# Expert-phase software pipeline on the tensor and scalar engines rewritten around one shared per-tile step

A Trainium2 kernel in raw Bass, reviewed for correctness before it was run.

## The reference

~~~python
import numpy as np
import jax
import jax.numpy as jnp
def _softmax(x, axis=-1):
    return jax.nn.softmax(x, axis=axis)
def _gelu(x):
    return jax.nn.gelu(x, approximate=True)
def _silu(x):
    return jax.nn.silu(x)
def _sigmoid(x):
    return jax.nn.sigmoid(x)
def _layernorm(x, axis=-1, eps=1e-05):
    m = jnp.mean(x, axis=axis, keepdims=True)
    v = jnp.var(x, axis=axis, keepdims=True)
    return (x - m) / jnp.sqrt(v + eps)
def _scatter_add(tgt, idx, src, axis=0):
    return tgt.at[idx].add(src)
def _segment_sum(src, seg, n):
    return jax.ops.segment_sum(src, seg, n)
kernel_name = 'mk_adaln_d1_jaxref_r8_78a280'
def setup_inputs(seed: int=0):
    np.random.seed(seed)
    _w = jnp.asarray
    def _L0_attn_setup():
        import jax, jax.numpy as jnp
        import numpy as np
        B, T, C = (8, 512, 128)
        def _wkv(w_decay, u_first, k, v):
            w = -jnp.exp(w_decay)
            u = u_first
            kt = jnp.transpose(k, (1, 0, 2))
            vt = jnp.transpose(v, (1, 0, 2))
            a0 = jnp.zeros((k.shape[0], k.shape[2]), dtype=k.dtype)
            b0 = jnp.zeros_like(a0)
            p0 = jnp.full_like(a0, -1e+38)
            def step(carry, kv):
                a, b, p = carry
                k_t, v_t = kv
                q = jnp.maximum(p, u + k_t)
                e1 = jnp.exp(p - q)
                e2 = jnp.exp(u + k_t - q)
                y = (e1 * a + e2 * v_t) / (e1 * b + e2)
                q2 = jnp.maximum(p + w, k_t)
                f1 = jnp.exp(p + w - q2)
                f2 = jnp.exp(k_t - q2)
                return ((f1 * a + f2 * v_t, f1 * b + f2, q2), y)
            _, y = jax.lax.scan(step, (a0, b0, p0), (kt, vt))
            return jnp.transpose(y, (1, 0, 2))
        key = jax.random.key(seed)
        ks = jax.random.split(key, 5)
        scales = (jnp.arange(C, dtype=jnp.float32) / C).reshape(1, 1, C)
        return {'x': jax.random.normal(ks[0], (B, T, C), dtype=jnp.float32), 'time_decay': scales, 'time_first': scales, 'time_mix_k': scales, 'time_mix_v': scales, 'time_mix_r': scales, 'Wk': jax.random.normal(ks[1], (C, C), dtype=jnp.float32) / np.sqrt(C), 'Wv': jax.random.normal(ks[2], (C, C), dtype=jnp.float32) / np.sqrt(C), 'Wr': jax.random.normal(ks[3], (C, C), dtype=jnp.float32) / np.sqrt(C), 'Wo': jax.random.normal(ks[4], (C, C), dtype=jnp.float32) / np.sqrt(C)}
    _L0_attn_in = _L0_attn_setup()
    def _L0_ffn_setup():
        import jax, jax.numpy as jnp
        import numpy as np
        JITTER_EPS = 0.01
        def phi_routing(logits, jitter_eps=JITTER_EPS):
            m, sel = jax.lax.top_k(logits, 2)
            T, E = logits.shape
            m1 = m[:, :1]
            factor1 = jnp.maximum(jnp.abs(logits), m1)
            mask1 = (m1 - logits) / factor1 > 2.0 * jitter_eps
            p1 = jax.nn.softmax(jnp.where(mask1, -jnp.inf, logits), axis=-1)
            mult1 = jnp.take_along_axis(p1, sel[:, :1], axis=-1)
            m2 = m[:, 1:2]
            factor2 = jnp.maximum(jnp.abs(logits), m2)
            mask2 = (m2 - logits) / factor2 > 2.0 * jitter_eps
            drop_top1 = jnp.arange(E)[None, :] == sel[:, :1]
            p2 = jax.nn.softmax(jnp.where(mask2 | drop_top1, -jnp.inf, logits), axis=-1)
            mult2 = jnp.take_along_axis(p2, sel[:, 1:2], axis=-1)
            return (jnp.concatenate([mult1, mult2], axis=-1), sel)
        key = jax.random.key(seed)
        k = jax.random.split(key, 5)
        B, S, H, F, E = (1, 64, 128, 512, 8)
        return {'hidden_states': jax.random.normal(k[0], (B, S, H), jnp.float32), 'gate_w': jax.random.normal(k[1], (E, H), jnp.float32) * 0.02, 'w1': jax.random.normal(k[2], (E, F, H), jnp.float32) * 0.02, 'w2': jax.random.normal(k[3], (E, H, F), jnp.float32) * 0.02, 'w3': jax.random.normal(k[4], (E, F, H), jnp.float32) * 0.02}
    _L0_ffn_in = _L0_ffn_setup()
    _L0_c = _w((lambda *s: np.random.randn(*s).astype(np.float32) * 0.05)(16, 128))
    _L0_wmod = _w((lambda *s: np.random.randn(*s).astype(np.float32) * 0.05)(128, 6 * 128) * 128 ** (-0.5))
    _d = {'L0_attn_x': _L0_attn_in['x'], 'L0_attn_time_decay': _L0_attn_in['time_decay'], 'L0_attn_time_first': _L0_attn_in['time_first'], 'L0_attn_time_mix_k': _L0_attn_in['time_mix_k'], 'L0_attn_time_mix_v': _L0_attn_in['time_mix_v'], 'L0_attn_time_mix_r': _L0_attn_in['time_mix_r'], 'L0_attn_Wk': _L0_attn_in['Wk'], 'L0_attn_Wv': _L0_attn_in['Wv'], 'L0_attn_Wr': _L0_attn_in['Wr'], 'L0_attn_Wo': _L0_attn_in['Wo'], 'L0_ffn_gate_w': _L0_ffn_in['gate_w'], 'L0_ffn_w1': _L0_ffn_in['w1'], 'L0_ffn_w2': _L0_ffn_in['w2'], 'L0_ffn_w3': _L0_ffn_in['w3'], 'L0_c': _L0_c, 'L0_wmod': _L0_wmod}
    _x0 = _d['L0_attn_x']
    _d['L0_attn_x'] = jax.random.normal(jax.random.fold_in(jax.random.key(seed), 1), (16, 256, 128), dtype=_x0.dtype)
    del _x0
    return _d
def reference(L0_attn_x, L0_attn_time_decay, L0_attn_time_first, L0_attn_time_mix_k, L0_attn_time_mix_v, L0_attn_time_mix_r, L0_attn_Wk, L0_attn_Wv, L0_attn_Wr, L0_attn_Wo, L0_ffn_gate_w, L0_ffn_w1, L0_ffn_w2, L0_ffn_w3, L0_c, L0_wmod):
    def _L0_attn_ref(x, time_decay, time_first, time_mix_k, time_mix_v, time_mix_r, Wk, Wv, Wr, Wo):
        import jax, jax.numpy as jnp
        import numpy as np
        B, T, C = (8, 512, 128)
        def _wkv(w_decay, u_first, k, v):
            w = -jnp.exp(w_decay)
            u = u_first
            kt = jnp.transpose(k, (1, 0, 2))
            vt = jnp.transpose(v, (1, 0, 2))
            a0 = jnp.zeros((k.shape[0], k.shape[2]), dtype=k.dtype)
            b0 = jnp.zeros_like(a0)
            p0 = jnp.full_like(a0, -1e+38)
            def step(carry, kv):
                a, b, p = carry
                k_t, v_t = kv
                q = jnp.maximum(p, u + k_t)
                e1 = jnp.exp(p - q)
                e2 = jnp.exp(u + k_t - q)
                y = (e1 * a + e2 * v_t) / (e1 * b + e2)
                q2 = jnp.maximum(p + w, k_t)
                f1 = jnp.exp(p + w - q2)
                f2 = jnp.exp(k_t - q2)
                return ((f1 * a + f2 * v_t, f1 * b + f2, q2), y)
            _, y = jax.lax.scan(step, (a0, b0, p0), (kt, vt))
            return jnp.transpose(y, (1, 0, 2))
        x_prev = jnp.pad(x, ((0, 0), (1, 0), (0, 0)))[:, :-1]
        xk = x_prev + time_mix_k * (x - x_prev)
        xv = x_prev + time_mix_v * (x - x_prev)
        xr = x_prev + time_mix_r * (x - x_prev)
        k = jnp.einsum('btc,dc->btd', xk, Wk)
        v = jnp.einsum('btc,dc->btd', xv, Wv)
        sr = jax.nn.sigmoid(jnp.einsum('btc,dc->btd', xr, Wr))
        wkv = _wkv(time_decay.reshape(-1), time_first.reshape(-1), k, v)
        return jnp.einsum('btc,dc->btd', sr * wkv, Wo)
    def _L0_ffn_ref(hidden_states, gate_w, w1, w2, w3):
        import jax, jax.numpy as jnp
        import numpy as np
        JITTER_EPS = 0.01
        def phi_routing(logits, jitter_eps=JITTER_EPS):
            m, sel = jax.lax.top_k(logits, 2)
            T, E = logits.shape
            m1 = m[:, :1]
            factor1 = jnp.maximum(jnp.abs(logits), m1)
            mask1 = (m1 - logits) / factor1 > 2.0 * jitter_eps
            p1 = jax.nn.softmax(jnp.where(mask1, -jnp.inf, logits), axis=-1)
            mult1 = jnp.take_along_axis(p1, sel[:, :1], axis=-1)
            m2 = m[:, 1:2]
            factor2 = jnp.maximum(jnp.abs(logits), m2)
            mask2 = (m2 - logits) / factor2 > 2.0 * jitter_eps
            drop_top1 = jnp.arange(E)[None, :] == sel[:, :1]
            p2 = jax.nn.softmax(jnp.where(mask2 | drop_top1, -jnp.inf, logits), axis=-1)
            mult2 = jnp.take_along_axis(p2, sel[:, 1:2], axis=-1)
            return (jnp.concatenate([mult1, mult2], axis=-1), sel)
        B, S, H = hidden_states.shape
        E = w1.shape[0]
        x = hidden_states.reshape(-1, H)
        logits = x @ gate_w.T
        routing_weights, selected = phi_routing(logits)
        T = x.shape[0]
        wte = jnp.zeros((T, E), x.dtype).at[jnp.arange(T)[:, None], selected].add(routing_weights)
        out = jnp.zeros_like(x)
        for e in range(E):
            h = jax.nn.silu(x @ w1[e].T) * (x @ w3[e].T)
            out = out + wte[:, e:e + 1] * (h @ w2[e].T)
        return out.reshape(B, S, H)
    x = L0_attn_x
    mod = (_silu(L0_c) @ L0_wmod).reshape(L0_c.shape[0], 6, 1, -1)
    sa, ca, ga, sb, cb, gb = (mod[:, 0], mod[:, 1], mod[:, 2], mod[:, 3], mod[:, 4], mod[:, 5])
    ga = (2 * (ga >= 0) - 1) * jnp.maximum(jnp.abs(ga), 0.25)
    gb = (2 * (gb >= 0) - 1) * jnp.maximum(jnp.abs(gb), 0.25)
    h = _layernorm(x, axis=-1) * (1 + ca) + sa
    x = x + ga * _L0_attn_ref(h, L0_attn_time_decay, L0_attn_time_first, L0_attn_time_mix_k, L0_attn_time_mix_v, L0_attn_time_mix_r, L0_attn_Wk, L0_attn_Wv, L0_attn_Wr, L0_attn_Wo)
    h = _layernorm(x, axis=-1) * (1 + cb) + sb
    x = x + gb * _L0_ffn_ref(h, L0_ffn_gate_w, L0_ffn_w1, L0_ffn_w2, L0_ffn_w3)
    return x
_drawn_inputs = setup_inputs
def setup_inputs(seed=0):
    import zlib
    import numpy as np
    out = dict(_drawn_inputs(seed))
    spreads = {}
    factors = {'L0_attn_time_decay': 6.445,
     'L0_attn_time_first': 6.385,
     'L0_attn_time_mix_k': 2.713,
     'L0_attn_time_mix_r': 3.431,
     'L0_ffn_gate_w': 8.0,
     'L0_ffn_w1': 8.0,
     'L0_ffn_w2': 8.0,
     'L0_ffn_w3': 8.0}
    for name, (base, spread) in spreads.items():
        noise = np.random.default_rng([zlib.crc32(name.encode()), seed]).standard_normal(out[name].shape)
        drawn = base * np.exp(spread * noise) if base else spread * noise
        out[name] = jnp.asarray(drawn.astype(out[name].dtype))
    for name, factor in factors.items():
        out[name] = (out[name] * factor).astype(out[name].dtype)
    return out
~~~

## The kernel before

This version passed the check below.

Parts that the change does not touch are left out, as marked.

~~~python
from contextlib import ExitStack
import concourse.bass as bass
from concourse import mybir
F32 = mybir.dt.float32
BF16 = mybir.dt.bfloat16
I32 = mybir.dt.int32
U32 = mybir.dt.uint32
ALU = mybir.AluOpType
ACT = mybir.ActivationFunctionType
AX_X = mybir.AxisListType.X
P = 128
B, T, C = 16, 256, 128
TOKENS = B * T
E, F = 8, 512
FB = F // P
CHUNK = 512
SEQS = CHUNK // T
TILES = CHUNK // P
NCH = TOKENS // CHUNK
PAIRT = 2 * TILES
REGION = TOKENS + P
DUMMY = E * REGION
ROW = C + 2
NT = 72
RING = 4
PAIR_DMAS = 16 * 2 * TILES
NEG = -1e38
DROP = -3e38
NOWHERE = 1 << 20
EPS = 1e-5
JITTER2 = 0.02
assert (2 * TOKENS + E * (P - 1)) // P <= NT and NT % RING == 0
def bc(ap, axis, n):
    u = ap.unsqueeze(axis)
# ... lines 35 to 37 left out
def block_program(nc, x_d, par_d, wproj_d, gatew_d, w1_d, w3_d, w2_d, cT_d, wmod_d, out_d):
    with ExitStack() as ctx:
        def sb(name, shape, dt=F32):
            return ctx.enter_context(nc.sbuf_tensor(name, shape, dt))
        sems = {}
        def S(name):
            if name not in sems:
                sems[name] = ctx.enter_context(nc.semaphore(name))
            return sems[name]
        rows_d = nc.dram_tensor("expert_rows", [DUMMY + P, ROW], F32, kind="Internal").ap()
        y_d = nc.dram_tensor("choice_rows", [2 * TOKENS, C], F32, kind="Internal").ap()
        gates_d = nc.dram_tensor("gate_scratch", [B, 2 * C], F32, kind="Internal").ap()
        bank = [ctx.enter_context(nc.psum_tensor(f"bank{i}", [P, 512], F32)) for i in range(8)]
# ... lines 51 to 123 left out
        LL = sb("LL", [P, 2, PAIRT, E])
# ... lines 125 to 154 left out
        plan = sb("plan", [P, 2])
        table = sb("table", [1, 2, NT], I32)
        X = [sb(f"X{i}", [P, ROW]) for i in range(RING)]
        xT = [sb(f"xT{i}", [P, P]) for i in range(2)]
# ... lines 159 to 171 left out
        def front(eng, step):
            step(0, 0)
            with eng.Fori(0, (NCH - 2) // 2, 1) as i:
                step(i * 2 + 1, 1)
                step(i * 2 + 2, 0)
# ... lines 177 to 179 left out
        def _(sp):
# ... lines 181 to 207 left out
            for b in range(RING):
                load_tile(b, b)
            with sp.Fori(1, NT // RING, 1) as i:
                for b in range(RING):
                    sp.wait_ge(S(f"y_landed{b}"), i * 16)
                    load_tile(i * RING + b, b)
            for b in range(RING):
                sp.wait_ge(S(f"y_landed{b}"), 16 * NT // RING)
            yv = y_d.rearrange("(g k p) c -> p g k c", g=2, p=P)
            for c in range(NCH):
# ... lines 218 to 227 left out
        def _(pool):
# ... lines 229 to 234 left out
            pool.affine_select(out=before[:], in_=before[:], compare_op=ALU.is_gt, fill=0.0, base=0,
                               pattern=[[1, P]], channel_multiplier=-1).then_inc(S("before_ready"), 1)
            fl = dict(allow_small_or_imprecise_dtypes=True)
            pool.iota(prio[:], [[-1, E]], base=E, channel_multiplier=0, **fl).then_inc(S("tables"), 1)
            pool.iota(ereg[:], [[REGION, E]], base=0, channel_multiplier=0, **fl).then_inc(S("tables"), 1)
# ... lines 240 to 267 left out
                            t = h * TILES + k
                            pool.indirect_dma_start(
                                rows_d, bass.IndirectOffsetOnAxis(ap=slot[:, g, t:t + 1].bitcast(U32), axis=0),
                                hrow[:, h, g, k, :], None).then_inc(S(f"rows_landed{h}"), 16)
            address(0)
            with pool.Fori(0, NCH // 2 - 1, 1) as q:
                scatter(q)
                for h in range(2):
                    pool.wait_ge(S(f"rows_landed{h}"), q * PAIR_DMAS + PAIR_DMAS)
                settle(pool)
                address(q + 1)
            scatter(NCH // 2 - 1)
            pool.wait_ge(S("pads_ready"), 1)
            for e in range(E):
                pool.indirect_dma_start(
                    rows_d, bass.IndirectOffsetOnAxis(ap=padidx[:, e:e + 1].bitcast(U32), axis=0),
                    padrow[:], None).then_inc(S("pads_landed"), 16)
            with pool.Fori(0, NT // RING, 1) as i:
                for b in range(RING):
                    pool.wait_ge(S("y_ready"), i * RING + (b + 1))
                    settle(pool)
                    pool.indirect_dma_start(
                        y_d, bass.IndirectOffsetOnAxis(ap=X[b][:, C:C + 1].bitcast(U32), axis=0), yy[b][:], None,
                        bounds_check=2 * TOKENS - 1, oob_is_err=False).then_inc(S(f"y_landed{b}"), 16)
        @block.tensor
        def _(pe):
            pe.wait_ge(S("cond_loaded"), 32)
            pe.wait_ge(S("csilu_ready"), 1)
            for n, j in enumerate((0, 1, 3, 4)):
                pe.matmul(pAttn[:, n * B:(n + 1) * B], wmod[:, j * C:(j + 1) * C], csilu[:], start=True, stop=True)
            for n, j in enumerate((2, 5)):
                m = pe.matmul(pBack[0:B, n * C:(n + 1) * C], csilu[:], wmod[:, j * C:(j + 1) * C],
                              start=True, stop=True)
            m.then_inc(S("mods_ready"), 1)
            pe.wait_ge(S("ident_ready"), 1)
            def turn1(c, first=False):
                pe.wait_ge(S("xn_ready"), c + 1)
                if not first:
                    pe.wait_ge(S("hT_ready"), c)
                for k in range(TILES):
                    m = pe.transpose(pXn[:, k * P:(k + 1) * P], xn[:, k, :], ident[:])
                m.then_inc(S("xnT_ready"), 1)
            def project(c, n, dst, done):
                pe.matmul(seq2(dst[:]), wnow[:, n, :], hT[:, :, 1:], start=True, stop=False)
                pe.matmul(seq2(dst[:]), wprev[:, n, :], hT[:, :, 0:T], start=False, stop=True).then_inc(S(done), 1)
            def proj_k(c, first=False):
                pe.wait_ge(S("hT_ready"), c + 1)
                if not first:
                    pe.wait_ge(S("z_ready"), c)
                project(c, 0, pK, "k_ready")
            def proj_v(c, first=False):
                if not first:
                    pe.wait_ge(S("vprods_ready"), c)
                project(c, 1, pV, "v_ready")
            def proj_r(c, first=False):
                if not first:
                    pe.wait_ge(S("garg_ready"), c)
                project(c, 2, pR, "r_ready")
            def step(c, parity):
                is0 = isinstance(c, int) and c == 0
                last = isinstance(c, int) and c >= NCH - 1
                ends = isinstance(c, int) and c == NCH
                if not last:
                    turn1(c + 1)
                if not is0:
                    pe.wait_ge(S("xn2_ready"), c)
                    for k in range(TILES):
                        m = pe.transpose(pXn2[:, k * P:(k + 1) * P], xn2[:, k, :], ident[:])
                    m.then_inc(S("xn2T_ready"), 1)
                if not last:
                    proj_k(c + 1)
                if not is0:
                    pe.wait_ge(S("h2T_ready"), c)
                    for k in range(TILES):
                        m = pe.matmul(pLogit[:, k * E:(k + 1) * E], h2T[:, k * P:(k + 1) * P], gatew[:],
                                      start=True, stop=True)
                    m.then_inc(S("logits_ready"), 1)
                    for k in range(TILES):
                        m = pe.transpose(pBack[:, k * P:(k + 1) * P], h2T[:, k * P:(k + 1) * P], ident[:])
                    m.then_inc(S("back_ready"), 1)
                if not last:
                    proj_v(c + 1)
                    proj_r(c + 1)
                if not ends:
                    pe.wait_ge(S("yT_ready"), c + 1)
                    for k in range(TILES):
                        m = pe.matmul(pAttn[:, k * P:(k + 1) * P], yT[:, k * P:(k + 1) * P],
                                      wog[:, bass.ds(c * SEQS + k // (TILES // SEQS), 1), :],
                                      start=True, stop=True)
                    m.then_inc(S("attn_ready"), 1)
                if parity == 0 and not is0:
                    q1 = c // 2 if isinstance(c, int) else step.pairs + 1
                    pe.wait_ge(S("hots_ready"), q1)
                    hv = hots[:].rearrange("p t e -> p (t e)")
                    pe.matmul(pRank, before[:], hv, start=True, stop=False)
                    for d in range(1, PAIRT):
                        m = pe.matmul(pRank[:, d * E:], ones[:], hv[:, 0:(PAIRT - d) * E],
                                      start=False, stop=d == PAIRT - 1)
                    for t in range(PAIRT):
                        m = pe.matmul(pCount, ones[:], hots[:, t, :], start=t == 0, stop=t == PAIRT - 1)
                    m.then_inc(S("ranks_ready"), 1)
            pe.wait_ge(S("proj_ready"), 1)
            turn1(0, first=True)
            proj_k(0, first=True)
            proj_v(0, first=True)
            proj_r(0, first=True)
            pe.wait_ge(S("gatew_loaded"), 16)
            pe.wait_ge(S("wog_ready"), 1)
            pe.wait_ge(S("before_ready"), 1)
            pe.wait_ge(S("ones_ready"), 1)
            step(0, 0)
            with pe.Fori(0, (NCH - 2) // 2, 1) as i:
                step.pairs = i
                step(i * 2 + 1, 1)
                step(i * 2 + 2, 0)
            step(NCH - 1, 1)
            step(NCH, 0)
            pe.wait_ge(S("plan_ready"), 1)
            for n in range(2):
                m = pe.transpose(pSmall[0:1, 256 + n * NT:256 + (n + 1) * NT], plan[0:NT, n:n + 1], ident[0:NT, 0:NT])
            m.then_inc(S("planT_ready"), 1)
            pe.wait_ge(S("table_ready"), 1)
            pe.wait_ge(S("experts_loaded"), 48)
            def turn_x(j, b, u, first=False):
                pe.wait_ge(S(f"tile_loaded{b}"), u)
                if not first:
                    pe.wait_ge(S("xT_ready"), j)
                pe.transpose(pXt[:, 0:P], X[b][:, 0:C], ident[:]).then_inc(S("tile_turned"), 1)
            def gate_up(j, b, first=False):
                off = pe.value_load(table[0:1, 1, bass.ds(j, 1)], min_val=0, max_val=(E - 1) * F)
                pe.wait_ge(S("xT_ready"), j + 1)
                if not first:
                    pe.wait_ge(S("h_ready"), j - 1)
                pe.matmul(pGate[b % 2][:], xT[b % 2][:], w1[:, bass.ds(off, F)], start=True, stop=True)\
                    .then_inc(S("gate_ready"), 1)
                pe.matmul(pUp[b % 2][:], xT[b % 2][:], w3[:, bass.ds(off, F)], start=True, stop=True)\
                    .then_inc(S("up_ready"), 1)
            def turn_h(j, b, first=False):
                pe.wait_ge(S("h_ready"), j + 1)
                if not first:
                    pe.wait_ge(S("hT_done"), j - 1)
                for k in range(FB):
                    m = pe.transpose(pHt[b % 2][:, k * P:(k + 1) * P], hh[b % 2][:, k * P:(k + 1) * P], ident[:])
                m.then_inc(S("h_turned"), 1)
            def down(j, b, first=False):
                off = pe.value_load(table[0:1, 1, bass.ds(j, 1)], min_val=0, max_val=(E - 1) * F)
                pe.wait_ge(S("hT_done"), j + 1)
                if not first:
                    pe.wait_ge(S("y_ready"), j)
                for k in range(FB):
                    m = pe.matmul(pY[:, 0:C], hhT[b % 2][:, k * P:(k + 1) * P], w2[:, bass.ds(off + k * P, P)],
                                  start=k == 0, stop=k == FB - 1)
                m.then_inc(S("down_ready"), 1)
            def loads(j):
                return 16 * (j // RING + 1)
            turn_x(0, 0, loads(0), first=True)
            for s in (0, 1):
                gate_up(s, s, first=True)
                turn_x(s + 1, s + 1, loads(s + 1))
                if s == 1:
                    turn_h(0, 0, first=True)
            with pe.Fori(0, (NT - RING) // RING, 1) as i:
                for u in range(RING):
                    s, b = i * RING + (2 + u), 2 + u
                    gate_up(s, b)
                    turn_x(s + 1, (b + 1) % RING, i * 16 + (16 + 16 * ((b + 1) // RING)))
                    turn_h(s - 1, b - 1)
                    down(s - 2, b - 2)
            for s in range(NT - 2, NT + 2):
                if s < NT:
                    gate_up(s, s % RING)
                if s + 1 < NT:
                    turn_x(s + 1, (s + 1) % RING, loads(s + 1))
                if s - 1 < NT:
                    turn_h(s - 1, (s - 1) % RING)
                down(s - 2, (s - 2) % RING)
        @block.scalar
        def _(act):
            act.preload_act_table_set("natural_log_exp_and_others")
            act.wait_ge(S("cond_loaded"), 32)
            act.activation(cexp[:], cT[:], ACT.Exp, scale=-1.0).then_inc(S("cexp_ready"), 1)
            act.wait_ge(S("par_loaded"), 32)
            act.activation(edecay[:], par[:, 0:1], ACT.Exp).then_inc(S("edecay_ready"), 1)
            act.wait_ge(S("eps_ready"), 1)
            def inv_std(c, mv, lnv, rstd, moments, logged, ready):
                act.wait_ge(S(moments), c + 1)
                act.activation(lnv[:], mv[:, :, 1], ACT.Ln, bias=eps[:, 0:1]).then_inc(S(logged), 1)
                act.wait_ge(S(logged), c + 1)
                act.activation(rstd[:], lnv[:], ACT.Exp, scale=-0.5).then_inc(S(ready), 1)
            def std1(c):
                inv_std(c, mv1, lnv1, rstd1, "moments1_ready", "lnv1_ready", "rstd1_ready")
            def std2(c):
                inv_std(c, mv2, lnv2, rstd2, "moments2_ready", "lnv2_ready", "rstd2_ready")
            def modulate1(c, first=False):
                act.wait_ge(S("xnT_ready"), c + 1)
                if not first:
                    act.wait_ge(S("r_ready"), c)
                for s in range(SEQS):
                    m = act.activation(hT[:, s, 1:], pXn[:, s * T:(s + 1) * T], ACT.Identity,
                                       scale=mods[:, 1, bass.ds(c * SEQS + s, 1)],
                                       bias=mods[:, 0, bass.ds(c * SEQS + s, 1)])
                m.then_inc(S("hT_ready"), 1)
            def modulate2(c):
                act.wait_ge(S("xn2T_ready"), c + 1)
                for s in range(SEQS):
                    m = act.activation(h2T[:, s * T:(s + 1) * T], pXn2[:, s * T:(s + 1) * T], ACT.Identity,
                                       scale=mods[:, 3, bass.ds(c * SEQS + s, 1)],
                                       bias=mods[:, 2, bass.ds(c * SEQS + s, 1)])
                m.then_inc(S("h2T_ready"), 1)
            def step(c, parity):
                is0 = isinstance(c, int) and c == 0
                last = isinstance(c, int) and c >= NCH - 1
                ends = isinstance(c, int) and c == NCH
                if not last:
                    std1(c + 1)
                if not is0:
                    std2(c - 1)
                if not ends:
                    act.wait_ge(S("args_ready"), c * 2 + 1)
                    act.activation(fac[:, 0:2, :], arg[:, 0:2, :], ACT.Exp, scale=-1.0).then_inc(S("facs_ready"), 1)
                    act.wait_ge(S("args_ready"), c * 2 + 2)
                    act.activation(fac[:, 2:4, :], arg[:, 2:4, :], ACT.Exp).then_inc(S("facs_ready"), 1)
                    act.wait_ge(S("r_ready"), c + 1)
                    act.activation(rabs[:], pR[:], ACT.Abs).then_inc(S("rabs_ready"), 1)
                    act.wait_ge(S("rabs_ready"), c + 1)
                    act.activation(rexp[:], rabs[:], ACT.Exp, scale=-1.0).then_inc(S("rexp_ready"), 1)
                if not last:
                    modulate1(c + 1)
                if not is0:
                    modulate2(c - 1)
                if not ends:
                    act.wait_ge(S("den_ready"), c + 1)
                    act.activation(lden[:], den[:], ACT.Ln).then_inc(S("lden_ready"), 1)
                if not is0:
                    act.wait_ge(S("back_ready"), c)
                    half = (parity + 1) % 2
                    sent = (c - 1) // 2 if isinstance(c, int) else step.pairs
                    act.wait_ge(S(f"dest_ready{half}"), sent + 1)
                    for g in range(2):
                        m = act.activation(hrow[:, half, g, :, 0:C], til(pBack[:]), ACT.Copy)
                    m.then_inc(S("rows_ready"), 1)
                if not ends:
                    act.wait_ge(S("garg_ready"), c + 1)
                    act.activation(gfac[:], garg[:], ACT.Exp).then_inc(S("gfac_ready"), 1)
                if parity == 0 and not is0:
                    q1 = c // 2 if isinstance(c, int) else step.pairs + 1
                    act.wait_ge(S("dif_ready"), q1)
                    act.activation(dexp[:], dif[:], ACT.Exp).then_inc(S("dexp_ready"), 1)
            std1(0)
            act.wait_ge(S("mods_fixed"), 1)
            modulate1(0, first=True)
            step(0, 0)
            with act.Fori(0, (NCH - 2) // 2, 1) as i:
                step.pairs = i
                step(i * 2 + 1, 1)
                step(i * 2 + 2, 0)
            step(NCH - 1, 1)
            step(NCH, 0)
            act.preload_act_table(ACT.Silu)
            def take_x(j, b, first=False):
                act.wait_ge(S("tile_turned"), j + 1)
                if not first:
                    act.wait_ge(S("up_ready"), j - 1)
                act.activation(xT[b % 2][:], pXt[:, 0:P], ACT.Copy).then_inc(S("xT_ready"), 1)
            def silu(j, b, first=False):
                act.wait_ge(S("gate_ready"), j + 1)
                if not first:
                    act.wait_ge(S("h_ready"), j - 1)
                act.activation(sg[b % 2][:], pGate[b % 2][:], ACT.Silu).then_inc(S("silu_ready"), 1)
            def weigh(j, b):
                act.wait_ge(S("down_ready"), j + 1)
                act.activation(yy[b][:], pY[:, 0:C], ACT.Copy, scale=X[b][:, C + 1:C + 2]).then_inc(S("y_ready"), 1)
            take_x(0, 0, first=True)
            for s in (0, 1):
                take_x(s + 1, s + 1, first=s == 0)
                silu(s, s, first=True)
            with act.Fori(0, (NT - RING) // RING, 1) as i:
                for u in range(RING):
                    s, b = i * RING + (2 + u), 2 + u
                    silu(s, b)
                    take_x(s + 1, (b + 1) % RING)
                    weigh(s - 2, b - 2)
            for s in range(NT - 2, NT + 2):
                if s < NT:
                    silu(s, s % RING)
                if s + 1 < NT:
                    take_x(s + 1, (s + 1) % RING)
                weigh(s - 2, (s - 2) % RING)
        @block.vector
        def _(dve):
            dve.memset(eps[:], EPS).then_inc(S("eps_ready"), 1)
            dve.memset(hT[:, :, 0], 0.0)
            dve.memset(pmax[:, :, 0], NEG)
            dve.memset(sa_[:, 0:1], 0.0)
            dve.memset(sb_[:, 0:1], 0.0)
            dve.memset(ones8[:], 1.0).then_inc(S("edges_ready"), 1)
            dve.wait_ge(S("cexp_ready"), 1)
            dve.tensor_scalar_add(cinv[:], cexp[:], 1.0).then_inc(S("cond"), 1)
            dve.wait_ge(S("cond"), 1)
            dve.reciprocal(cinv[:], cinv[:]).then_inc(S("cond"), 1)
            dve.wait_ge(S("cond"), 2)
            dve.tensor_tensor(csilu[:], cT[:], cinv[:], ALU.mult).then_inc(S("csilu_ready"), 1)
            def stats(c, bn, mv, told, ready):
                for k in range(TILES):
                    m = dve.bn_stats(bn[:, k, :], xs[:, bass.ds(c * TILES + k, 1), :])
                m.then_inc(S(told), 1)
                dve.wait_ge(S(told), c + 1)
                settle(dve)
                for k in range(TILES):
                    m = dve.bn_aggr(mv[:, k, :], bn[:, k, :])
                m.then_inc(S(ready), 1)
            def stats1(c):
                stats(c, bn1, mv1, "stats1", "moments1_ready")
            def stats2(c):
                stats(c, bn2, mv2, "stats2", "moments2_ready")
            def norm(c, dst, mv, rstd, ready):
                for k in range(TILES):
                    m = dve.tensor_scalar(dst[:, k, :], xs[:, bass.ds(c * TILES + k, 1), :], mv[:, k, 0:1],
                                          rstd[:, k:k + 1], ALU.subtract, ALU.mult)
                m.then_inc(S(ready), 1)
            def norm1(c, first=False):
                dve.wait_ge(S("rstd1_ready"), c + 1)
                if not first:
                    dve.wait_ge(S("xnT_ready"), c)
                norm(c, xn, mv1, rstd1, "xn_ready")
            def norm2(c):
                dve.wait_ge(S("rstd2_ready"), c + 1)
                norm(c, xn2, mv2, rstd2, "xn2_ready")
            dve.wait_ge(S("x_head"), 16)
            stats1(0)
            norm1(0, first=True)
            dve.wait_ge(S("mods_ready"), 1)
            mp = pAttn[:, 0:4 * B].rearrange("p (m b) -> p m b", m=4)
            for m_, one in ((0, 0.0), (1, 1.0), (2, 0.0), (3, 1.0)):
                m = dve.tensor_scalar_add(mods[:, m_, :], mp[:, m_, :], one)
            m.then_inc(S("mods_fixed"), 1)
            gp = pBack[0:B, 0:2 * C]
            dve.tensor_scalar(gsign[:], gp, 0.0, 2.0, ALU.is_ge, ALU.mult).then_inc(S("gate_parts"), 1)
            dve.tensor_copy(graw[:], gp).then_inc(S("gate_parts"), 1)
            dve.wait_ge(S("gate_parts"), 2)
            dve.scalar_tensor_tensor(gabs[:], graw[:], -1.0, graw[:], ALU.mult, ALU.max).then_inc(S("gate_parts"), 1)
            dve.tensor_scalar_add(gone[:], gsign[:], -1.0).then_inc(S("gate_parts"), 1)
            dve.wait_ge(S("gate_parts"), 4)
            dve.scalar_tensor_tensor(gfix[:], gabs[:], 0.25, gone[:], ALU.max, ALU.mult).then_inc(S("gfix_ready"), 1)
            dve.wait_ge(S("par_loaded"), 32)
            for n in range(3):
                m = dve.tensor_scalar(wnow[:, n, :], wproj[:, n, :], par[:, 2 + n:3 + n], None, ALU.mult)
            m.then_inc(S("wnow_ready"), 1)
            dve.wait_ge(S("edecay_ready"), 1)
            dve.tensor_scalar(wdecay[:], edecay[:], -1.0, None, ALU.mult).then_inc(S("wdecay_ready"), 1)
            dve.wait_ge(S("wnow_ready"), 1)
            dve.tensor_tensor(wprev[:], wproj[:, 0:3, :], wnow[:], ALU.subtract).then_inc(S("proj_ready"), 1)
            dve.wait_ge(S("edges_ready"), 1)
            dve.wait_ge(S("wdecay_ready"), 1)
            dve.wait_ge(S("tables"), 7)
            def decay_args(c):
                dve.wait_ge(S("k_ready"), c + 1)
                for s in range(SEQS):
                    m = dve.tensor_tensor_scan(pmax[:, s, 1:], wdecay[:, 0:1].to_broadcast([P, T]),
                                               pK[:, s * T:(s + 1) * T], NEG, ALU.add, ALU.max)
                m.then_inc(S("pmax_ready"), 1)
                dve.wait_ge(S("pmax_ready"), c + 1)
                dve.tensor_tensor(seq2(z[:]), seq2(pK[:]), pmax[:, :, 0:T], ALU.subtract).then_inc(S("z_ready"), 1)
                dve.wait_ge(S("z_ready"), c + 1)
                dve.tensor_scalar(arg[:, 0, :], z[:], edecay[:, 0:1], 0.0, ALU.add, ALU.max)
                dve.tensor_scalar(arg[:, 1, :], z[:], par[:, 1:2], 0.0, ALU.add, ALU.max).then_inc(S("args_ready"), 1)
                dve.tensor_scalar(arg[:, 2, :], z[:], edecay[:, 0:1], 0.0, ALU.add, ALU.min)
                dve.tensor_scalar(arg[:, 3, :], z[:], par[:, 1:2], 0.0, ALU.add, ALU.min).then_inc(S("args_ready"), 1)
            def recur(c):
                dve.wait_ge(S("facs_ready"), c * 2 + 2)
                dve.wait_ge(S("v_ready"), c + 1)
                dve.tensor_tensor(fv[:], f2, pV[:], ALU.mult).then_inc(S("fv_ready"), 1)
                dve.tensor_tensor_scan(sb_[:, 1:], f1, f2, 0.0, ALU.mult, ALU.add).then_inc(S("b_ready"), 1)
                dve.wait_ge(S("fv_ready"), c + 1)
                dve.tensor_tensor_scan(sa_[:, 1:], f1, fv[:], 0.0, ALU.mult, ALU.add).then_inc(S("a_ready"), 1)
                dve.tensor_tensor(ev[:], e2, pV[:], ALU.mult).then_inc(S("vprods_ready"), 1)
                dve.wait_ge(S("b_ready"), c + 1)
                dve.tensor_tensor(den0[:], e1, sb_[:, 0:CHUNK], ALU.mult).then_inc(S("den0_ready"), 1)
                dve.wait_ge(S("a_ready"), c + 1)
                dve.tensor_tensor(num0[:], e1, sa_[:, 0:CHUNK], ALU.mult).then_inc(S("num0_ready"), 1)
                dve.wait_ge(S("den0_ready"), c + 1)
                dve.tensor_tensor(den1[:], den0[:], e2, ALU.add).then_inc(S("den1_ready"), 1)
                dve.wait_ge(S("num0_ready"), c + 1)
                dve.wait_ge(S("vprods_ready"), c + 1)
                dve.tensor_tensor(num[:], num0[:], ev[:], ALU.add).then_inc(S("num_ready"), 1)
                dve.wait_ge(S("den1_ready"), c + 1)
                dve.wait_ge(S("rexp_ready"), c + 1)
                dve.scalar_tensor_tensor(den[:], rexp[:], 1.0, den1[:], ALU.add, ALU.mult).then_inc(S("den_ready"), 1)
            ROUTE = 18
            def route(q, c1):
                n = [0]
                def link(m):
                    n[0] += 1
                    m.then_inc(S("route_step"), 1)
                    dve.wait_ge(S("route_step"), q * ROUTE + n[0])
                L1, L2 = LL[:, 0], LL[:, 1]
                def choose(g):
                    link(dve.tensor_reduce(top[:, g, :], LL[:, g], AX_X, ALU.max))
                    link(dve.tensor_tensor(eq[:, g], LL[:, g], bc(top[:, g, :], 2, E), ALU.is_equal))
                    link(dve.tensor_tensor(pick[:, g], eq[:, g], bc(prio[:], 1, PAIRT), ALU.mult))
                    link(dve.tensor_reduce(pbest[:, g, :], pick[:, g], AX_X, ALU.max))
                    link(dve.tensor_tensor(hot[:, g], pick[:, g], bc(pbest[:, g, :], 2, E), ALU.is_equal))
                choose(0)
                link(dve.scalar_tensor_tensor(L2, hot[:, 0], DROP, L1, ALU.mult, ALU.add))
                choose(1)
                dve.tensor_tensor(hots[:], hot[:, 0], hot[:, 1], ALU.add).then_inc(S("hots_ready"), 1)
                flat = lambda t: t[:].rearrange("p g t e -> p (g t) e")
                topb = bc(top[:].rearrange("p g t -> p (g t)"), 2, E)
                dve.tensor_tensor(flat(dif), flat(LL), topb, ALU.subtract).then_inc(S("dif_ready"), 1)
                link(dve.scalar_tensor_tensor(flat(mag), flat(LL), -1.0, flat(LL), ALU.mult, ALU.max))
                link(dve.tensor_tensor(flat(lim), flat(mag), topb, ALU.max))
                dve.wait_ge(S("dif_ready"), q + 1)
                link(dve.scalar_tensor_tensor(flat(keep), flat(lim), -JITTER2, flat(dif), ALU.mult, ALU.is_le))
                dve.wait_ge(S("dexp_ready"), q + 1)
                link(dve.tensor_tensor(kexp[:], keep[:], dexp[:], ALU.mult))
                link(dve.tensor_reduce(ksum[:], kexp[:], AX_X, ALU.add))
                for h in range(2):
                    dve.wait_ge(S(f"dest_ready{h}"), q + 1)
                for h in range(2):
                    dve.reciprocal(hrow[:, h, :, :, C + 1], ksum[:, :, h * TILES:(h + 1) * TILES])
                dve.wait_ge(S("ranks_ready"), q + 1)
                link(dve.tensor_tensor(pos[:], pRank.rearrange("p (t e) -> p t e", e=E), bc(base[:], 1, PAIRT),
                                       ALU.add))
                dve.tensor_tensor(base[:], base[:], pCount, ALU.add).then_inc(S("ranks_read"), 1)
                link(dve.tensor_tensor(hpos[:], hot[:], bc(pos[:], 1, 2), ALU.mult))
                with nc.allow_low_precision(reason="row numbers are whole and under 2**24"):
                    dve.tensor_reduce(slot[:], hpos[:], AX_X, ALU.add).then_inc(S("slots_ready"), 1)
                dve.wait_ge(S("ranks_read"), q + 1)
                assert n[0] == ROUTE
            def step(c, parity):
                is0 = isinstance(c, int) and c == 0
                last = isinstance(c, int) and c >= NCH - 1
                ends = isinstance(c, int) and c == NCH
                if not last:
                    stats1(c + 1)
                if not is0:
                    dve.wait_ge(S("attn_ready"), c)
                    xc = xs[:, bass.ds((c - 1) * TILES, TILES), :]
                    dve.tensor_tensor(xc, xc, til(pAttn[:]), ALU.add).then_inc(S("x1_ready"), 1)
                    dve.wait_ge(S("x1_ready"), c)
                    settle(dve)
                    stats2(c - 1)
                if not ends:
# ... lines 711 to 726 left out
                if not ends:
# ... lines 728 to 730 left out
                    dve.tensor_tensor(yT[:], num[:], gfac[:], ALU.mult).then_inc(S("yT_ready"), 1)
                if parity == 0 and not is0:
                    route(c // 2 - 1 if isinstance(c, int) else step.pairs, c)
            step(0, 0)
            dve.wait_ge(S("x_rest"), 16)
            with dve.Fori(0, (NCH - 2) // 2, 1) as i:
                step.pairs = i
                step(i * 2 + 1, 1)
# ... lines 739 to 763 left out
            dve.wait_ge(S("planT_ready"), 1)
            dve.tensor_copy(table[:].rearrange("p n t -> p (n t)"), pSmall[0:1, 256:256 + 2 * NT])\
                .then_inc(S("table_ready"), 1)
            def hidden(j, b, first=False):
# ... lines 768 to 772 left out
            def take_h(j, b, first=False):
# ... lines 774 to 776 left out
                dve.tensor_copy(hhT[b % 2][:], pHt[b % 2][:]).then_inc(S("hT_done"), 1)
            hidden(0, 0, first=True)
            hidden(1, 1, first=True)
            take_h(0, 0, first=True)
            hidden(2, 2)
            take_h(1, 1, first=True)
            hidden(3, 3)
            take_h(2, 2)
            with dve.Fori(0, NT // RING - 1, 1) as i:
                for u in range(RING):
                    hidden(i * RING + (RING + u), u)
                    take_h(i * RING + (RING + u - 1), (u + 3) % RING)
            take_h(NT - 1, NT - 1)
            for c in range(NCH):
                ks = slice(c * TILES, (c + 1) * TILES)
# ... lines 792 to 801 left out
def kernel(L0_attn_x, L0_attn_time_decay, L0_attn_time_first, L0_attn_time_mix_k, L0_attn_time_mix_v,
           L0_attn_time_mix_r, L0_attn_Wk, L0_attn_Wv, L0_attn_Wr, L0_attn_Wo, L0_ffn_gate_w, L0_ffn_w1,
           L0_ffn_w2, L0_ffn_w3, L0_c, L0_wmod):
    import numpy as np
    import concourse.bacc as bacc
    from concourse.bass_utils import run_bass_kernel_spmd
    a = np.asarray
# ... lines 809 to 822 left out
    aps = [nc.dram_tensor("in_" + k, v.shape, mybir.dt.from_np(v.dtype), kind="ExternalInput").ap()
           for k, v in arrays.items()]
    out = nc.dram_tensor("out", (B, T, C), F32, kind="ExternalOutput").ap()
# ... lines 826 to 829 left out
~~~

## The change

The per-tile pipeline of the expert phase was spelled out three times on each of the tensor and scalar engines: prologue, hardware loop and epilogue. The change folds each engine's copies into one `tile_step(s, b)`, whose guards and `first` flags are chosen from `s` when it is a Python integer. The hardware loop is realigned to whole rings of four, so the ring slot `b` is simply 0 to 3. The first four steps run flat, 17 loop trips follow, and two flat steps drain the pipeline.

~~~diff
--- before.py
+++ after.py
@@ -419,29 +419,26 @@
                                   start=k == 0, stop=k == FB - 1)
                 m.then_inc(S("down_ready"), 1)
             def loads(j):
                 return 16 * (j // RING + 1)
+            def tile_step(s, b):
+                flat = isinstance(s, int)
+                if not flat or s < NT:
+                    gate_up(s, b, first=flat and s < 2)
+                if not flat or s + 1 < NT:
+                    turn_x(s + 1, (b + 1) % RING, loads(s + 1) if flat else i * 16 + 32 + 16 * ((b + 1) // RING))
+                if not flat or 0 <= s - 1 < NT:
+                    turn_h(s - 1, (b - 1) % RING, first=flat and s < 3)
+                if not flat or s >= 2:
+                    down(s - 2, (b - 2) % RING, first=flat and s < 3)
             turn_x(0, 0, loads(0), first=True)
-            for s in (0, 1):
-                gate_up(s, s, first=True)
-                turn_x(s + 1, s + 1, loads(s + 1))
-                if s == 1:
-                    turn_h(0, 0, first=True)
-            with pe.Fori(0, (NT - RING) // RING, 1) as i:
-                for u in range(RING):
-                    s, b = i * RING + (2 + u), 2 + u
-                    gate_up(s, b)
-                    turn_x(s + 1, (b + 1) % RING, i * 16 + (16 + 16 * ((b + 1) // RING)))
-                    turn_h(s - 1, b - 1)
-                    down(s - 2, b - 2)
-            for s in range(NT - 2, NT + 2):
-                if s < NT:
-                    gate_up(s, s % RING)
-                if s + 1 < NT:
-                    turn_x(s + 1, (s + 1) % RING, loads(s + 1))
-                if s - 1 < NT:
-                    turn_h(s - 1, (s - 1) % RING)
-                down(s - 2, (s - 2) % RING)
+            for s in range(RING):
+                tile_step(s, s)
+            with pe.Fori(0, NT // RING - 1, 1) as i:
+                for b in range(RING):
+                    tile_step(i * RING + (RING + b), b)
+            for s in (NT, NT + 1):
+                tile_step(s, s % RING)
         @block.scalar
         def _(act):
             act.preload_act_table_set("natural_log_exp_and_others")
             act.wait_ge(S("cond_loaded"), 32)
@@ -536,24 +533,24 @@
                 act.activation(sg[b % 2][:], pGate[b % 2][:], ACT.Silu).then_inc(S("silu_ready"), 1)
             def weigh(j, b):
                 act.wait_ge(S("down_ready"), j + 1)
                 act.activation(yy[b][:], pY[:, 0:C], ACT.Copy, scale=X[b][:, C + 1:C + 2]).then_inc(S("y_ready"), 1)
+            def tile_step(s, b):
+                flat = isinstance(s, int)
+                if not flat or s < NT:
+                    silu(s, b, first=flat and s < 2)
+                if not flat or s + 1 < NT:
+                    take_x(s + 1, (b + 1) % RING, first=flat and s < 1)
+                if not flat or s >= 2:
+                    weigh(s - 2, (b - 2) % RING)
             take_x(0, 0, first=True)
-            for s in (0, 1):
-                take_x(s + 1, s + 1, first=s == 0)
-                silu(s, s, first=True)
-            with act.Fori(0, (NT - RING) // RING, 1) as i:
-                for u in range(RING):
-                    s, b = i * RING + (2 + u), 2 + u
-                    silu(s, b)
-                    take_x(s + 1, (b + 1) % RING)
-                    weigh(s - 2, b - 2)
-            for s in range(NT - 2, NT + 2):
-                if s < NT:
-                    silu(s, s % RING)
-                if s + 1 < NT:
-                    take_x(s + 1, (s + 1) % RING)
-                weigh(s - 2, (s - 2) % RING)
+            for s in range(RING):
+                tile_step(s, s)
+            with act.Fori(0, NT // RING - 1, 1) as i:
+                for b in range(RING):
+                    tile_step(i * RING + (RING + b), b)
+            for s in (NT, NT + 1):
+                tile_step(s, s % RING)
         @block.vector
         def _(dve):
             dve.memset(eps[:], EPS).then_inc(S("eps_ready"), 1)
             dve.memset(hT[:, :, 0], 0.0)
~~~

## The check

The check is the build for the chip, then a run in the instruction-level simulator with its race detector on. The run must end, and the outputs must be finite and agree with the reference within bounds. The ways it can end:

A. it passes
B. a data race: two accesses to the same memory (SBUF, PSUM or DRAM) that nothing orders, a PSUM bank conflict among them
C. a semaphore race: a wait that different increments can meet, or an increment or clear that is not ordered with a wait and can change what the wait sees
D. deadlock or hang: instructions wait on each other for ever, whether the build finds the cycle, the simulator stops, or the run times out
E. NaN or inf turns up in an output or on the way
F. wrong values: finite, but they differ from the reference by more than the check allows
G. a read of memory that was never written or still holds another tile's data, or an access out of bounds
H. the build refuses the kernel: no space, an operand or instruction that the hardware rules do not allow, or a check of the builder such as low-precision accumulation
I. the chip stops the program with an error

## The review, before the run

**Step coverage.** `NT` is 72 and `RING` is 4. The old loop ran 17 trips over s = 2..69, and s = 70..73 were flat. The new flat part covers s = 0..3. `Fori(0, NT // RING - 1, 1)` gives i = 0..16, so `i * RING + (RING + b)` covers s = 4..71. The tail covers s = 72 and 73. The end of `Fori` is exclusive, because the old epilogue resumed at 70 = 2 + 4·17.

**Guards inside the loop (least trusted).** `if not flat or s + 1 < NT:` is always true when `s` is a loop expression. The old loop stopped at s = 69, so its unguarded `turn_x(s + 1)` reached at most tile 70. The old flat epilogue skipped the call at s = 71. The new loop includes s = 71 (i = 16, b = 3), and there the tensor engine issues `turn_x(72, 0, …)` for a tile that does not exist.
- The wait is `i * 16 + 32 + 16 * ((b + 1) // RING)` = 256 + 32 + 16 = 304 on `tile_loaded0`.
- The sync engine loads slot 0 once in `load_tile(b, b)` and 17 times in `Fori(1, NT // RING, 1)`. That is 18 loads at 16 each, or 288.
- `load_tile`'s body is not shown, but `loads(j)` and the 16-per-load waits fix the increment. No 19th load exists, so 304 is never reached.

**Scalar engine, same trip.** `take_x(72, 0)` runs under the same always-true guard and waits for `tile_turned` ≥ 73. Only 72 real turns exist, and the 73rd is the blocked one.
- The scalar engine stops before `weigh(69)`, and the tensor engine before `turn_h(70)` and `down(69)`.
- `y_ready` therefore stays at 69. The gpsimd loop waits for 70, and the sync engine's final `wait_ge(S(f"y_landed{b}"), 16 * NT // RING)` cannot complete for slots 1 to 3.
- The vector engine waits in `take_h(70)` for the transpose from `turn_h(70)`. No engine can release another.

**Other loop waits.** For s = 4i + 4 + b, `loads(s + 1)` is 16·(i + 2 + (b + 1)//4), which equals the new expression. The count is right for every real tile. The free variable `i` in `tile_step` is read only on the non-flat path, inside the live `Fori`.

**`first` flags.** These were checked against the old code.
- `gate_up` and `silu` are first for s < 2, as before.
- `take_x(1)` is first, as before.
- `turn_h(1)` and `down(0)` now drop waits whose thresholds were zero (`hT_done` ≥ j − 1 = 0 and `y_ready` ≥ 0), so nothing is lost.

**Prologue order on the scalar engine.** `silu(s)` now precedes `take_x(s + 1)`. `silu(0)` needs `gate_up(0)`, which needs only `take_x(0)`. `silu(1)` needs `take_x(1)`, which is done in step 0. There is no cycle there.

**Buffers.** `pXt` is rewritten after `xT_ready` ≥ j. `xT[b % 2]` is rewritten after `up_ready` ≥ j − 1. `pGate` and `pUp` follow `h_ready` ≥ j − 1, and `pY` follows `y_ready` ≥ j. These orderings are unchanged. Slot arithmetic `(b - 1) % RING` and `(b - 2) % RING` matches s − 1 and s − 2, because s ≡ b mod 4. X and yy slots are reused only after `y_landed`, as before.

**Indices.** `table[0:1, 1, bass.ds(j, 1)]` is read with j at most 71, in bounds. `turn_x(72)` uses j only in semaphore thresholds, so no out-of-range address is formed for the build to refuse.

**Drain.** At s = 72, only `turn_h(71)` and `down(70)` would run on the tensor engine. At s = 73, only `down(71)` would run. The scalar engine would run `weigh(70)` and `weigh(71)`. This is correct, but neither engine reaches it.

**Numerics and layout.** No operand, dtype or formula changes.

Chances: A 2%, B 1%, C 1%, D 93%, E 0.5%, F 0.5%, G 1%, H 0.5%, I 0.5%.

Forecast: D

## The result

The version deadlocked.

~~~text
DeadlockException: Deadlock detected!
simulate(): machine quiescent with 5 timeline(s) still parked — deadlock:
  core 0 I-1185: parked on SemWait { wait: SyncWait { sync_type: semaphore, id: 115, ant_name: Some("tile_loaded0"), wait_mode: sem_ge_reg, wait_value: None, wait_reg: Some("PE_tmp_1182") }, receive_overhead_ns: 12 }
  core 0 I-1650: parked on SemWait { wait: SyncWait { sync_type: semaphore, id: 170, ant_name: Some("tile_turned"), wait_mode: sem_ge_reg, wait_value: None, wait_reg: Some("Activation_tmp_1647") }, receive_overhead_ns: 4 }
  core 0 I-225: parked on SemWait { wait: SyncWait { sync_type: semaphore, id: 120, ant_name: Some("y_landed1"), wait_mode: sem_ge_imm, wait_value: Some(288), wait_reg: None }, receive_overhead_ns: 0 }
  core 0 I-2373: parked on SemWait { wait: SyncWait { sync_type: semaphore, id: 175, ant_name: Some("h_turned"), wait_mode: sem_ge_reg, wait_value: None, wait_reg: Some("DVE_tmp_2357") }, receive_overhead_ns: 11 }
  core 0 I-468: parked on SemWait { wait: SyncWait { sync_type: semaphore, id: 146, ant_name: Some("y_ready"), wait_mode: sem_ge_reg, wait_value: None, wait_reg: Some("Pool_tmp_465") }, receive_overhead_ns: 8 }
  The program has branches, so an instruction said to be still to come may never run.
  Core 0: PE is stuck at I-1185 (EventSemaphore, just before kernel.py:395): tile_loaded0 (Sem115) is 288 and must be >= 304. Everything found on this core that adds to it has run; SP I-156 (DMACopy, kernel.py:207) is the last in program order.
  Core 0: PL is stuck at I-468 (EventSemaphore, just before kernel.py:289): y_ready (Sem146) is 69 and must be >= 70. ACT I-1623 (Activation, kernel.py:536) adds 1 on each pass of its loop, and ACT is stuck in that loop at I-1650; 5 more instructions would add to it.
  Core 0: SP is stuck at I-225 (EventSemaphore, just before kernel.py:219): y_landed1 (Sem120) is 272 and must be >= 288. PL I-471 (DMACopy, kernel.py:289) adds 16 on each pass of its loop, and PL is stuck in that loop at I-468.
  Core 0: DVE is stuck at I-2373 (EventSemaphore, just before kernel.py:774): h_turned (Sem175) is 70 and must be >= 71. PE I-959 (Matmult, kernel.py:410) adds 1 on each pass of its loop, and PE is stuck in that loop at I-1185; 4 more instructions would add to it.
  Core 0: ACT is stuck at I-1650 (EventSemaphore, just before kernel.py:528): tile_turned (Sem170) is 72 and must be >= 73. PE I-949 (Matmult, kernel.py:395) adds 1 on each pass of its loop, and PE is stuck in that loop at I-1185; 3 more instructions would add to it.
~~~

## The repair

A later version passed the same check. Against the failing version:

~~~diff
--- before.py
+++ after.py
@@ -427,22 +427,22 @@
                 if not flat or s + 1 < NT:
                     turn_x(s + 1, (b + 1) % RING, loads(s + 1) if flat else i * 16 + 32 + 16 * ((b + 1) // RING))
                 if not flat or 0 <= s - 1 < NT:
                     turn_h(s - 1, (b - 1) % RING, first=flat and s < 3)
                 if not flat or s >= 2:
                     down(s - 2, (b - 2) % RING, first=flat and s < 3)
             turn_x(0, 0, loads(0), first=True)
             for s in range(RING):
                 tile_step(s, s)
-            with pe.Fori(0, NT // RING - 1, 1) as i:
+            with pe.Fori(0, NT // RING - 2, 1) as i:
                 for b in range(RING):
                     tile_step(i * RING + (RING + b), b)
-            for s in (NT, NT + 1):
+            for s in range(NT - RING, NT + 2):
                 tile_step(s, s % RING)
         @block.scalar
         def _(act):
             act.preload_act_table_set("natural_log_exp_and_others")
             act.wait_ge(S("cond_loaded"), 32)
             act.activation(cexp[:], cT[:], ACT.Exp, scale=-1.0).then_inc(S("cexp_ready"), 1)
             act.wait_ge(S("par_loaded"), 32)
             act.activation(edecay[:], par[:, 0:1], ACT.Exp).then_inc(S("edecay_ready"), 1)
             act.wait_ge(S("eps_ready"), 1)
@@ -539,22 +539,22 @@
                 if not flat or s < NT:
                     silu(s, b, first=flat and s < 2)
                 if not flat or s + 1 < NT:
                     take_x(s + 1, (b + 1) % RING, first=flat and s < 1)
                 if not flat or s >= 2:
                     weigh(s - 2, (b - 2) % RING)
             take_x(0, 0, first=True)
             for s in range(RING):
                 tile_step(s, s)
-            with act.Fori(0, NT // RING - 1, 1) as i:
+            with act.Fori(0, NT // RING - 2, 1) as i:
                 for b in range(RING):
                     tile_step(i * RING + (RING + b), b)
-            for s in (NT, NT + 1):
+            for s in range(NT - RING, NT + 2):
                 tile_step(s, s % RING)
         @block.vector
         def _(dve):
             dve.memset(eps[:], EPS).then_inc(S("eps_ready"), 1)
             dve.memset(hT[:, :, 0], 0.0)
             dve.memset(pmax[:, :, 0], NEG)
             dve.memset(sa_[:, 0:1], 0.0)
             dve.memset(sb_[:, 0:1], 0.0)
             dve.memset(ones8[:], 1.0).then_inc(S("edges_ready"), 1)
~~~

## Which parts matter

Each of these was run through the same check:

- only the part of the repair at lines 436 to 439 (from `with pe.Fori(0, NT // RING - 1, 1) as i:`) of the failing version: deadlocked, as before
- only the part of the repair at lines 548 to 551 (from `with act.Fori(0, NT // RING - 1, 1) as i:`) of the failing version: deadlocked, as before

## Why

**The fault.** In `tile_step`, each bounds test is bypassed when `s` is a loop expression: `if not flat or s + 1 < NT:` is then always true. The new loops on the tensor and scalar engines are both `Fori(0, NT // RING - 1, 1)`, so i runs from 0 to 16 and `i * RING + (RING + b)` runs from 4 to 71. At s = 71 (i = 16, b = 3) the call that looks one tile ahead should be skipped, but it is issued for tile 72. Only tiles 0 to 71 exist. The old loops ended at s = 69, so their lookahead stopped at tile 70, and a flat epilogue skipped the call at s = 71.

**The tensor engine.** Its order at s = 71 is `gate_up(71)`, `turn_x(72)`, `turn_h(70)`, `down(69)`. The wait in `turn_x(72)` is `i * 16 + 32 + 16 * ((b + 1) // RING)` = 256 + 32 + 16 = 304 on `tile_loaded0`. The sync engine loads slot 0 once before its loop and 17 times in `sp.Fori(1, NT // RING, 1)`, which gives 18 · 16 = 288. The tool reports "tile_loaded0 (Sem115) is 288 and must be >= 304" and that everything found on this core that adds to it has run. This wait has no holder. It is an unsatisfiable wait, not a cycle, and the other four engines starve behind it.

**The other engines.**
- The scalar engine's order is `silu(71)`, `take_x(72)`, `weigh(69)`. `take_x(72)` needs `tile_turned` at 73. The 73rd increment is the transpose that follows the tensor engine's blocked wait, so the value stays at 72.
- The vector engine's `take_h(70)` needs `h_turned` at 71. `turn_h(70)` comes after `turn_x(72)` on the tensor engine, so only `turn_h(0)` to `turn_h(69)` have run and the value is 70.
- gpsimd needs `y_ready` at 70. `weigh(69)` comes after `take_x(72)` on the scalar engine, so the value is 69.
- The sync engine has finished its loads and is in its closing `y_landed` waits. Tile 69 is slot 1, and its scatter on gpsimd comes after gpsimd's blocked wait. `y_landed1` is therefore 17 · 16 = 272 and not 288.

**The repair.** On both engines the loop shrinks to `NT // RING - 2` = 16 trips, s = 4 to 67, and the tail becomes `range(NT - RING, NT + 2)`, s = 68 to 73. Step 71 now has an integer `s`, so `72 < NT` is false and the call for tile 72 is not emitted. Within each engine the two changed lines belong together: the tail takes over the four steps that the loop gave up.

Both halves are needed, and the runs of parts decide this. With only the tensor half the run still deadlocked. By the code, the scalar engine still asks for a 73rd turn and never reaches `weigh(69)`. With only the scalar half it also deadlocked. By the code, the tensor engine still asks for 304.

The repair is a cure. It removes the demand for a nonexistent tile and leaves every wait on a real tile in place. The wait formula, the `first` flags, the slot arithmetic and the new order of `silu` before `take_x` have nothing to do with the fault, and the repair leaves them alone.

**Not settled.** The parked lists of the two partial runs are not printed, so where each engine stopped in them is read from the code. A run-time guard around the lookahead inside the loop was not run.

## On a chip

A chip would hang too: 18 loads of 16 can never bring `tile_loaded0` to 304, so the tensor engine would wait until the execute times out. This rests on the code's arithmetic and on the Trainium skill's "Debugging Trainium Hangs", which lists unsatisfiable semaphore waits among the causes of kernel hangs; no run on a chip is shown.

## The review in hindsight

The review was right, and the deciding step was to set the last loop trip against the bypassed guard: "The new loop includes s = 71 (i = 16, b = 3), and there the tensor engine issues `turn_x(72, 0, …)` for a tile that does not exist." It then worked out 304 against 288, the two numbers that the tool printed.

Comparing the old loop's last step, 69, with the new one's, 71, was what made the lost epilogue guard visible. The review also found the scalar engine's separate demand for `tile_turned` at 73, which is why one half of the repair is not enough. Its predicted stopping points were `y_ready` at 69, the vector engine in `take_h(70)`, and the sync engine's final waits on slots 1 to 3. All agree with the tool's list, which shows the sync engine parked on slot 1.

The body of `load_tile` was left out of the listing. The review said so and inferred 16 per load from the waits, and the reported 288 confirms it. No real flaw stands out.

## What to carry to other kernels

When prologue, loop and epilogue are folded into one body whose guards hold only for Python integers, treat every guard as absent inside the hardware loop. Put the last trip's numbers into each lookahead call, and compare the wait it emits with the total of all increments that exist. If the last trip steps outside the range, leave the final steps flat, and do so on every engine that carries the same lookahead: here, repairing one engine alone still deadlocked.
